# A change to a kernel

A Trainium2 kernel in raw Bass. Each change is traced through the code before it is run; then its result is given, and at the end why.

## The inputs

From the reference program:

~~~python
kernel_name = 'mk_decoder_postln_d1_seqx_r4_3b62a7'
~~~

The reference program's inputs, by name, type and shape:

~~~text
x: float32 [16, 256, 512]
ctx_2048: float32 [16, 256, 512]
L0_attn_Wq: float32 [3, 512, 512]
L0_attn_Wk: float32 [3, 512, 512]
L0_attn_Wv: float32 [3, 512, 512]
L0_attn_fc_w: float32 [512, 512]
L0_attn_fc_b: float32 [512]
L0_xattn_gamma: float32 []
L0_ffn_W_up: float32 [2048, 512]
L0_ffn_W_gate: float32 [2048, 512]
L0_ffn_W_down: float32 [512, 2048]
~~~

## The kernel

This version passes the check below. Parts that the changes do not touch are left out, as marked.

~~~python
from contextlib import ExitStack
import concourse.bass as bass
from concourse import mybir
F32 = mybir.dt.float32
F16 = mybir.dt.float16
ACT = mybir.ActivationFunctionType
ALU = mybir.AluOpType
AXX = mybir.AxisListType.X
RMAX = bass.bass_isa.ReduceOp.max
P = 128
EPS_LN = 1e-5
EPS_Q = 1e-8
class Signal:
    def __init__(self, sem, per, by=1):
        self.sem, self.per, self.by = sem, per, by
    def at(self, batch, count):
        return (batch * self.per + count) * self.by
def decoder_layer(nc, x, xT, ctx_n, ctx_t, wq, wk, wv, fcT, fcb, gamma, wu, wg, wd, out):
    B, N, E = x.shape
    H = wq.shape[0]
    F = wu.shape[1]
    KT = E // P
    MT = N // P
    DH = 32
    XH = N // DH
    HG = P // DH
    FT = F // P
    PAIRS = FT // 2
    assert (E, N, XH, PAIRS, H, MT, KT) == (512, 256, 8, 8, 3, 2, 4)
    TOP = 1024.0
    DOWN = 2.0 ** -14
    WTOP = 4096.0
    QS = 64.0
    KTOP = 4096.0
    MROW = 4096.0
    X2S = 32.0
    HS = 2.0 ** -13
    ESC = 1.0 / (DOWN * TOP ** 3 * E ** 0.5)
    ASC = 1.0 / (DOWN * WTOP * H * TOP ** 2)
    XSC = 1.0 / (QS * KTOP * DH ** 0.5)
    DSC = 1.0 / (HS * X2S * X2S)
    BLOCKS = [("G", 0, 0), ("G", 0, 1), ("G", 1, 0), ("G", 1, 1), ("S", 0, 0), ("G", 2, 0), ("G", 2, 1),
              ("S", 1, 0), ("S", 2, 0)] + [("V", h, m) for h in range(H) for m in range(MT)]
    GV = [j for j, b in enumerate(BLOCKS) if b[0] != "S"]
    SB = [j for j, b in enumerate(BLOCKS) if b[0] == "S"]
    NBLK = len(BLOCKS)
    NGV = len(GV)
    TILES = XH * KT
    GT = TILES // MT
    XT = (12, 14)
    S1_TURN = 12
    s1_of = {j: range(GT * j // S1_TURN, GT * (j + 1) // S1_TURN) if j < S1_TURN
             else range(*((0, 0) if j == S1_TURN else (GT + 2 * (j - S1_TURN) - 2, GT + 2 * (j - S1_TURN))))
             for j in range(NBLK)}
    S1_BLOCKS = s1_of[NBLK - 1].stop
    S1_SLOTS = (TILES - S1_BLOCKS) // HG
    assert S1_BLOCKS + HG * S1_SLOTS == TILES and S1_SLOTS < KT
    with ExitStack() as ctx:
        def sb(name, shape, dt):
            return ctx.enter_context(nc.sbuf_tensor(name, shape, dt))
        def signal(name, per, by=1):
            return Signal(ctx.enter_context(nc.semaphore(name)), per, by)
        bank = {n: ctx.enter_context(nc.psum_tensor("bank_" + n, [P, 512], F32))
                for n in ("L0", "L1", "S0", "S1", "U", "G", "O", "T")}
        L = [bank["L0"], bank["L1"]]
        S = [bank["S0"], bank["S1"]]
        BANK = ([bank["U"], bank["G"]] + L) * 4
        BANK = BANK[:NBLK] + [L[1], L[0]]
        T16 = bank["T"][:, :].bitcast(F16)
        def s1_bank(t):
            return S[1] if t >= S1_BLOCKS else S[t % 2]
        def s2_banks(ffn):
            return [S[0]] if ffn else [S[0], bank["U"], bank["G"]]
        A = sb("score_matrix", [P, 2, H, KT, E], F16)
        Bm = sb("value_matrix", [P, 2, H, KT, E], F16)
        Wu = sb("ternary_up", [P, KT, F], F16)
        Wg = sb("ternary_gate", [P, KT, F], F16)
        Wd = sb("ternary_down", [P, FT, E], F16)
        stage = sb("stage", [P, 1024], F32)
        xTs = sb("xT_split", [P, 2, KT, N], F16)
        xn = sb("x_rows", [P, MT, E], F32)
        work_a = sb("work_a", [P, 6144], F32)
        work_b = sb("work_b", [P, 6144], F32)
        work_c = sb("work_c", [P, 8192], F32)
        keys_t = sb("ctx_columns", [P, KT, N], F32)
        ksplit = sb("key_split", [P, 2, MT, E], F16)
        Gs = work_a[:, 0:2048].bitcast(F16).rearrange("p (b s k n) -> p b s k n", b=2, s=2, k=KT)
        Vs = work_a[:, 2048:5120].bitcast(F16).rearrange("p (s h m e) -> p s h m e", s=2, h=H, m=MT)
        we = work_a[:, 5120:6144].rearrange("p (b m n) -> p b m n", b=2, m=MT)
        den = work_a[:, 5120:5632]
        x1 = work_b[:, 0:1024].rearrange("p (m e) -> p m e", m=MT)
        hl = work_b[:, 1024:2048].bitcast(F16).rearrange("p (s m e) -> p s m e", s=2, m=MT)
        Qst = work_b[:, 2048:4096].bitcast(F16).rearrange("p (h e) -> p h e", h=XH)
        Kst = work_b[:, 4096:6144].bitcast(F16).rearrange("p (h e) -> p h e", h=XH)
        Pe = work_c[:, 0:2048].rearrange("p (v e) -> p v e", v=HG)
        Psum = work_c[:, 2048:4096].rearrange("p (v e) -> p v e", v=HG)
        x2 = work_c[:, 4096:5120].rearrange("p (m e) -> p m e", m=MT)
        x2T = work_c[:, 5120:6144].bitcast(F16).rearrange("p (s k n) -> p s k n", s=2, k=KT)
        hs = work_c[:, 6144:7168].bitcast(F16).rearrange("p (b s e n) -> p b s e n", b=2, s=2, e=2)
        th = work_c[:, 7168:8192].rearrange("p (b e) -> p b e", b=2)
        ws = sb("weight_split", [P, 2, H, MT, N], F16)
        fcb_b = sb("fcb_b", [P, E], F32)
        gam = sb("gam", [P, 1], F32)
        ones = sb("ones", [P, P], F32)
        id16 = sb("id16", [P, P], F16)
        id32 = sb("id32", [P, P], F32)
        mhalf = sb("mhalf", [P, MT], F32)
        eps = sb("eps", [P, MT], F32)
        nm = sb("neg_max_rows", [GT, MT, 2, P], F16)
        xmx = sb("cross_max", [P, TILES], F32)
        cm = sb("col_max", [P, H, MT], F32)
        nb = sb("exp_bias", [P, H, MT], F32)
        sm = sb("exp_sum", [P, H, MT], F32)
        rs = sb("exp_sum_inv", [P, H, MT], F32)
        r4 = sb("weight_scale", [P, H, MT], F32)
        bst = [sb(f"bn{r}", [P, MT, 6], F32) for r in range(3)]
        mv = [sb(f"mean_var{r}", [P, MT, 2], F32) for r in range(3)]
        ve = [sb(f"var_eps{r}", [P, MT], F32) for r in range(3)]
        rstd = [sb(f"rstd{r}", [P, MT], F32) for r in range(3)]
        sc = sb("scales", [P, 24], F32)
        (am_x, amr_x, inv_x, s_x, sq_x, esc, asc, am_c, amr_c, inv_c, s_c, xsc, c_esc, c_asc, am_w, amr_w,
         inv_w, s_w) = (sc[:, n:n + 1] for n in range(18))
        part = sb("abs_parts", [P, 3, 16], F32)
        tot = sb("abs_total", [P, 3], F32)
        wmax = sb("matrix_max", [P, 2, H], F32)
        mean_w = sb("weight_mean", [P, 3], F32)
        thr = sb("threshold", [P, 3], F32)
        nthr = sb("neg_threshold", [P, 3], F32)
        fsc = sb("ffn_scales", [P, 4], F32)
        half_u, gd, dsc = (fsc[:, n:n + 1] for n in range(3))
        wd_place = Wd[:, :, :].rearrange("p k e -> p (k e)").bitcast(F32)
        ring = [work_a[:, 0:2048], work_a[:, 2048:4096], work_a[:, 4096:6144],
                wd_place[:, 0:2048], wd_place[:, 2048:4096]]
        raw = [Bm[:, :, :, :, :].rearrange("p s h k e -> p (s h k e)").bitcast(F32), work_b[:, :]]
        stg = work_c[:, :].rearrange("p (c f) -> p c f", c=4)
        consts = signal("consts", 0)
        small_ld = signal("small_ld", 0, 16)
        w_ld = [signal(f"w_ld{n}", 0, 16) for n in range(5)]
        ab_mm = signal("ab_mm", 0)
        ab_ev = signal("ab_ev", 0)
        f_ld = [signal(f"f_ld{n}", 0, 16) for n in range(4)]
        f_abs = signal("f_abs", 0)
        f_tot = signal("f_tot", 0)
        f_mm = signal("f_mm", 0)
        prep = signal("prep", 0)
        am_w_rdy = signal("am_w_rdy", 0)
        amr_w_rdy = signal("amr_w_rdy", 0)
        sw_rdy = signal("sw_rdy", 0)
        ab_hi = signal("ab_hi", 0)
        ab_lo = signal("ab_lo", 0)
        quant = signal("quant", 0)
        krow = signal("krow", 0)
        xT_ld = signal("xT_ld", 1, 16)
        am_x_rdy = signal("am_x_rdy", 1)
        amr_x_rdy = signal("amr_x_rdy", 1)
        xs_step = signal("xs_step", 5)
        xT_hi = signal("xT_hi", 1)
        xT_lo = signal("xT_lo", 1)
        xn_ld = signal("xn_ld", 1, 16)
        xb_rdy = signal("xb_rdy", 1)
        l_mm = signal("l_mm", NBLK + MT)
        gv_hi = signal("gv_hi", NGV)
        gv_lo = signal("gv_lo", NGV)
        cmax = signal("cmax", H)
        bias_rdy = signal("bias_rdy", H)
        e_done = signal("e_done", H)
        sum_inv = signal("sum_inv", H)
        wsc_rdy = signal("wsc_rdy", H)
        w_hi = signal("w_hi", H)
        w_lo = signal("w_lo", H)
# ... lines 171 to 184 left out
        s1_mm = signal("s1_mm", TILES)
        s1_max = signal("s1_max", TILES)
# ... lines 187 to 221 left out
        def run_stages(eng, stage_of):
            flags = lambda i: (i < B, 1 <= i <= B, 2 <= i <= B + 1, i + 1 < B, i >= 3)
            for i in range(3):
                stage_of(i, *flags(i))
            with eng.Fori(3, B - 1) as i:
                stage_of(i, *flags(3))
            for i in range(B - 1, B + 3):
                stage_of(i, *flags(i))
        SEQ = [(wq, 0), (wk, 0), (wq, 1), (wk, 1), (wq, 2), (wk, 2), (fcT, None), (wv, 0), (wv, 1), (wv, 2)]
        SLOT = [0, 1, 2, 3, 4, 0, 1, 2, 3, 4]
        SLOT_READ = {5: KT, 6: KT, 7: 2 * KT, 8: 2 * KT, 9: 3 * KT}
        B_SPLIT = (2, 3, 4)
        F_SUM = (7, 18)
        ring_of = lambda n: ring[SLOT[n]]
        @block.sync
        def _(sp):
            sp.dma_start(fcb_b[:, :], fcb.partition_broadcast(P)).then_inc(small_ld.sem, 16)
            sp.dma_start(gam[:, :], gamma.partition_broadcast(P)).then_inc(small_ld.sem, 16)
            def load_w(n):
                w, h = SEQ[n]
                src = (w[h] if h is not None else w).rearrange("(k p) e -> p k e", p=P)
                if n in SLOT_READ:
                    sp.wait_ge(ab_mm.sem, ab_mm.at(0, SLOT_READ[n]))
                sp.dma_start(ring_of(n)[:, :].rearrange("p (k e) -> p k e", k=KT), src).then_inc(
                    w_ld[SLOT[n]].sem, 16)
            def load_f(m, c):
                src = [wu, wg, wd][m].rearrange("(k p) f -> p k f", p=P)
                sp.wait_ge(quant.sem, quant.at(0, 4 * (m - 1) + c + 1)) if m else None
                if m < 2:
                    sp.dma_start(stg[:, c, :], src[:, c, :]).then_inc(f_ld[c].sem, 16)
                else:
                    sp.dma_start(stg[:, c, :].rearrange("p (k e) -> p k e", e=E),
                                 src[:, 4 * c:4 * c + 4, :]).then_inc(f_ld[c].sem, 16)
# ... lines 255 to 316 left out
        def _(pool):
# ... lines 318 to 327 left out
            def all_max(rdy, done, dst, src, b, k=1):
                pool.wait_ge(rdy.sem, rdy.at(b, k))
                if not isinstance(b, int):
                    g.tensor_tensor(pause_c if rdy is am_c_rdy else pause_x, mhalf[:, 0:1], mhalf[:, 0:1],
                                    ALU.add)
                g.partition_all_reduce(dst, src, P, RMAX).then_inc(done.sem, 1)
            def rstd_of(r, b):
                pool.wait_ge(ln_ag[r].sem, ln_ag[r].at(b, MT))
                g.tensor_tensor(ve[r][:, :], mv[r][:, :, 1], eps[:, :], ALU.add).then_inc(ln_ve[r].sem, 1)
                pool.wait_ge(ln_ve[r].sem, ln_ve[r].at(b, 1))
                g.tensor_tensor(rstd[r][:, :], ve[r][:, :], mhalf[:, :], ALU.pow).then_inc(ln_rs[r].sem, 1)
# ... lines 339 to 345 left out
            def stages(i, att, cross, ffn, nxt, last_out):
                b, f = i - 1, i - 2
                def add_tiles(u):
                    lt, grp = u % KT, u // KT
                    for v in range(HG):
                        n = u * HG + v
                        pool.wait_ge(s2_exp.sem, s2_exp.at(b, n + 1))
                        if lt == 0:
                            if v == 0:
                                pool.wait_ge(den_mm.sem, den_mm.at(b, grp))
                            g.tensor_tensor(Psum[:, v, :], Pe[:, v, :], ones[:, 0:1].to_broadcast([P, E]),
                                            ALU.mult).then_inc(p_add.sem, 1)
                        else:
                            pool.wait_ge(p_add.sem, p_add.at(b, n - HG + 1))
                            g.tensor_tensor(Psum[:, v, :], Psum[:, v, :], Pe[:, v, :],
# ... lines 361 to 382 left out
        def _(act):
            a = nc.scalar
            def split_hi(dst, n, h):
                act.wait_ge(sw_rdy.sem, sw_rdy.at(0, n + 1))
                if n:
                    act.wait_ge(ab_lo.sem, ab_lo.at(0, H))
                a.activation(dst[:, 0, h].rearrange("p k e -> p (k e)"), raw[n][:, h * KT * E:(h + 1) * KT * E],
                             ACT.Copy, scale=s_w).then_inc(ab_hi.sem, 1)
            def xT_split_hi(b):
                act.wait_ge(xs_step.sem, xs_step.at(b, 3))
                a.activation(xTs[:, 0].rearrange("p k n -> p (k n)"), stage[:, :], ACT.Copy,
                             scale=s_x).then_inc(xT_hi.sem, 1)
# ... lines 395 to 402 left out
            def stages(i, att, cross, ffn, nxt, last_out):
                b, f = i - 1, i - 2
                def weight_hi(h):
                    act.wait_ge(wsc_rdy.sem, wsc_rdy.at(i, h + 1))
                    for m in range(MT):
                        last = a.activation(ws[:, 0, h, m, :], we[:, h % 2, m, :], ACT.Copy,
                                            scale=r4[:, h, m:m + 1])
                    last.then_inc(w_hi.sem, 1)
                for j, (kind, h, m) in enumerate(BLOCKS):
                    if isinstance(i, int) and i == 0 and j in B_SPLIT:
                        split_hi(Bm, 1, B_SPLIT.index(j))
                    if att:
                        act.wait_ge(l_mm.sem, l_mm.at(i, j + 1))
                        if kind == "S":
# ... lines 417 to 423 left out
                            last.then_inc(e_done.sem, 1)
                        else:
                            dst = (Gs[:, h % 2, 0, 2 * m:2 * m + 2, :].rearrange("p k n -> p (k n)")
                                   if kind == "G" else Vs[:, 0, h, m, :])
                            a.activation(dst, BANK[j][:, :], ACT.Copy, scale=DOWN).then_inc(gv_hi.sem, 1)
                        if j - 1 in SB:
                            weight_hi(SB.index(j - 1))
                    if ffn and j == 10:
                        act.wait_ge(x2_rdy.sem, x2_rdy.at(f, 1))
# ... lines 433 to 448 left out
                    if ffn and j in XT:
                        s = XT.index(j)
                        act.wait_ge(xt_mm.sem, xt_mm.at(f, s + 1))
                        a.activation(x2T[:, s].rearrange("p k n -> p (k n)"), T16, ACT.Copy).then_inc(
                            xt_ev.sem, 1)
                def exps(u, v):
                    n = u * HG + v
                    act.wait_ge(s2_mm.sem, s2_mm.at(b, n + 1))
                    if n >= HG:
                        act.wait_ge(p_add.sem, p_add.at(b, n - HG + 1))
                    banks = s2_banks(ffn)
                    a.activation(Pe[:, v, :], banks[n % len(banks)][:, :], ACT.Exp, scale=xsc).then_inc(s2_exp.sem, 1)
                def hidden_hi(u):
                    act.wait_ge(p_rdy.sem, p_rdy.at(f, u + 1))
                    a.activation(hs[:, u % 2, 0].rearrange("p e n -> p (e n)"), th[:, u % 2, :],
                                 ACT.Copy).then_inc(h_hi.sem, 1)
                if nxt and not cross:
                    act.wait_ge(l_mm.sem, l_mm.at(i, NBLK))
                    xT_split_hi(i + 1)
                for u in range(8):
                    if cross:
                        if u == 0:
                            act.wait_ge(xsc_rdy.sem, xsc_rdy.at(b, 1))
                        exps(u, 0)
                    if ffn and u:
                        hidden_hi(u - 1)
                    if cross:
                        exps(u, 1)
                    if ffn:
                        act.wait_ge(u_mm.sem, u_mm.at(f, u + 1))
                        a.activation(th[:, u % 2, :], bank["U"][:, :], ACT.Tanh, scale=half_u).then_inc(
                            th_rdy.sem, 1)
                    if cross:
                        exps(u, 2)
                        exps(u, 3)
                    if u == 2 and att:
                        act.wait_ge(x1_rdy.sem, x1_rdy.at(i, 1))
                        if ffn:
                            act.wait_ge(xt_mm.sem, xt_mm.at(f, 2))
                        a.activation(hl[:, 0].rearrange("p m e -> p (m e)"),
                                     xn[:, :, :].rearrange("p m e -> p (m e)"), ACT.Copy,
                                     scale=QS).then_inc(q_hi.sem, 1)
                    if u == 6 and nxt and cross:
                        xT_split_hi(i + 1)
                if ffn:
                    hidden_hi(PAIRS - 1)
            run_stages(act, stages)
        @block.tensor
        def _(pe):
            t_ = nc.tensor
            pe.wait_ge(consts.sem, consts.at(0, 7))
            def abs_sum(m):
                pe.wait_ge(f_tot.sem, f_tot.at(0, m + 1))
                t_.matmul(bank["O"][:, m:m + 1], ones[:, :], tot[:, m:m + 1], start=True,
                          stop=True).then_inc(f_mm.sem, 1)
            for t in range(2 * H * KT):
                h, et = t // KT % H, t % KT
                if t < H * KT:
                    nl, nr = 2 * h, 2 * h + 1
                else:
                    nl, nr = 7 + h, 6
                if et == 0:
                    for n in (nl, nr):
                        pe.wait_ge(w_ld[SLOT[n]].sem, w_ld[SLOT[n]].at(0, SLOT[:n + 1].count(SLOT[n])))
                if t >= 4:
                    pe.wait_ge(ab_ev.sem, ab_ev.at(0, t - 3))
                lhs = ring_of(nl).rearrange("p (k e) -> p k e", k=KT)
                rhs = ring_of(nr).rearrange("p (k e) -> p k e", k=KT)
                for k in range(KT):
                    last = t_.matmul(BANK[t % 4][:, :], lhs[:, k, et * P:(et + 1) * P], rhs[:, k, :],
                                     start=(k == 0), stop=(k == KT - 1))
                last.then_inc(ab_mm.sem, 1)
                if t in F_SUM:
                    abs_sum(F_SUM.index(t))
            def split_products(dst, terms, between=None):
                for n, (lhs, rhs) in enumerate(terms):
                    if between and n == len(terms) // 2:
                        between()
                    last = t_.matmul(dst, lhs, rhs, start=(n == 0), stop=(n == len(terms) - 1))
                return last
            PARTS = ((0, 0), (0, 1), (1, 0))
            def stages(i, att, cross, ffn, nxt, last_out):
                b, f = i - 1, i - 2
                def s1(t):
                    h, qt = t // KT, t % KT
                    if t % GT == 0:
                        grp = t // GT
                        pe.wait_ge(q_st[grp].sem, q_st[grp].at(b, 3 * HG))
                        pe.wait_ge(k_st[grp].sem, k_st[grp].at(b, 3 * HG))
                    if t == 0:
                        pe.wait_ge(s2_exp.sem, s2_exp.at(b - 1, TILES))
                        pe.wait_ge(s1_max.sem, s1_max.at(b - 1, TILES))
                    elif t >= S1_BLOCKS:
                        pe.wait_ge(s1_max.sem, s1_max.at(b, t))
                    elif t >= 2:
                        pe.wait_ge(s1_max.sem, s1_max.at(b, t - 1))
                    t_.matmul(s1_bank(t)[:, :], Qst[0:96, h, qt * P:(qt + 1) * P], Kst[0:96, h, :], start=True,
                              stop=True).then_inc(s1_mm.sem, 1)
                def max_rows(grp):
                    pe.wait_ge(s1_max.sem, s1_max.at(b, GT * (grp + 1)))
                    if ffn:
                        pe.wait_ge(xt_ev.sem, xt_ev.at(f, grp + 1))
                    t_.transpose(bank["T"][0:GT, 0:P], xmx[:, GT * grp:GT * (grp + 1)],
                                 id32[:, :]).then_inc(nt_mm.sem, 1)
                def denom(batch, grp):
                    pe.wait_ge(p_add.sem, p_add.at(batch, (grp + 1) * GT))
                    pe.wait_ge(nm_lo.sem, nm_lo.at(batch, MT))
                    for v in range(HG):
                        last = t_.matmul(bank["T"][v * DH:(v + 1) * DH, :], ones[:, 0:DH], Psum[:, v, :],
                                         start=True, stop=True, skip_group_check=True)
                    last.then_inc(den_mm.sem, 1)
                for j, (kind, h, m) in enumerate(BLOCKS):
                    pend = list(s1_of.get(j, ())) if cross else []
                    def s1_next():
                        if pend:
                            s1(pend.pop(0))
                    if att:
                        bk = BANK[j]
                        if j == 0:
                            pe.wait_ge(xT_lo.sem, xT_lo.at(i, 1))
                            if isinstance(i, int) and i == 0:
                                pe.wait_ge(ab_lo.sem, ab_lo.at(0, H))
                                pe.wait_ge(ab_ev.sem, ab_ev.at(0, 2 * H * KT))
                        if kind == "V" and isinstance(i, int) and i == 0:
                            pe.wait_ge(ab_lo.sem, ab_lo.at(0, H + h + 1))
                        if j < 2:
                            if ffn:
                                rdy = (t_rdy, p_rdy)[j]
                                pe.wait_ge(rdy.sem, rdy.at(f - 1, PAIRS))
                        elif j < 4:
                            if ffn:
                                pe.wait_ge(y3_rdy.sem, y3_rdy.at(f - 1, MT))
                            pe.wait_ge(y1_rdy.sem, y1_rdy.at(i - 1, MT))
                        elif (j - 4) in SB:
                            pe.wait_ge(e_done.sem, e_done.at(i, SB.index(j - 4) + 1))
                        else:
                            pe.wait_ge(gv_lo.sem, gv_lo.at(i, GV.index(j - 4) + 1))
                        if kind == "G":
                            for c in range(2):
                                cols = slice((2 * m + c) * P, (2 * m + c + 1) * P)
                                last = split_products(bk[:, c * N:(c + 1) * N], [
                                    (A[:, pl, h, k, cols], xTs[:, pr, k, :]) for pl, pr in PARTS for k in range(KT)])
                                if c == 0:
                                    s1_next()
                        elif kind == "S":
                            pe.wait_ge(gv_lo.sem, gv_lo.at(i, GV.index(BLOCKS.index(("G", h, 1))) + 1))
                            for c in range(MT):
                                last = split_products(bk[:, c * N:(c + 1) * N], [
                                    (xTs[:, pl, k, c * P:(c + 1) * P], Gs[:, h % 2, pr, k, :])
                                    for pl, pr in PARTS for k in range(KT)])
                                if c == 0:
                                    s1_next()
                        else:
                            last = split_products(bk[:, :], [
                                (xTs[:, pl, k, m * P:(m + 1) * P], Bm[:, pr, h, k, :])
                                for pl, pr in PARTS for k in range(KT)], s1_next)
                        last.then_inc(l_mm.sem, 1)
                    while pend:
                        s1_next()
                    if isinstance(i, int) and i == 0 and j == 12:
                        abs_sum(2)
                    if ffn and j == 0:
                        denom(f, 1)
                    if cross and j == S1_TURN + 1:
                        max_rows(0)
                    if ffn and j in XT:
                        s = XT.index(j)
                        rdy = (x2_hi, x2_lo)[s]
                        pe.wait_ge(rdy.sem, rdy.at(f, 1))
                        if s == 0:
                            pe.wait_ge(den_inv.sem, den_inv.at(f, 2 * MT))
                        else:
                            pe.wait_ge(xt_ev.sem, xt_ev.at(f, 1))
                            if cross:
                                pe.wait_ge(nm_lo.sem, nm_lo.at(b, 1))
                        for k in range(KT):
                            for mt in range(MT):
                                c0 = k * N + mt * P
                                last = t_.transpose(T16[:, c0:c0 + P], hl[:, s, mt, k * P:(k + 1) * P], id16[:, :])
                        last.then_inc(xt_mm.sem, 1)
                if att:
                    pe.wait_ge(w_lo.sem, w_lo.at(i, H))
                    pe.wait_ge(gv_lo.sem, gv_lo.at(i, NGV - 1))
                    for n in range(MT):
                        j = NBLK + n
                        for h in range(H):
                            for m in range(MT):
                                if (h, m) == (H - 1, MT - 1):
                                    pe.wait_ge(gv_lo.sem, gv_lo.at(i, NGV))
                                for pl, pr in PARTS:
                                    last = t_.matmul(BANK[j][:, :], ws[:, pl, h, m, n * P:(n + 1) * P],
                                                     Vs[:, pr, h, m, :], start=(h == m == pl == pr == 0),
                                                     stop=(h == H - 1 and m == MT - 1 and pl == 1))
                        last.then_inc(l_mm.sem, 1)
                def s2(u, v):
                    n = u * HG + v
                    h, lt = HG * (u // KT) + v, u % KT
                    if n % GT == 0:
                        pe.wait_ge(nm_st.sem, nm_st.at(b, 2 * (n // GT + 1)))
                        pe.wait_ge(krow.sem, krow.at(0, 1))
                    banks = s2_banks(ffn)
                    if n >= len(banks):
                        pe.wait_ge(s2_exp.sem, s2_exp.at(b, n + 1 - len(banks)))
                    if n == 0:
                        pe.wait_ge(s1_max.sem, s1_max.at(b, S1_BLOCKS))
                    t_.matmul(banks[n % len(banks)][:, :], Kst[0:98, h, lt * P:(lt + 1) * P], Qst[0:98, h, :], start=True,
                              stop=True).then_inc(s2_mm.sem, 1)
                def hidden(u, W, dst, done, free):
                    for e in range(2):
                        v = 2 * (dst is bank["G"]) + e
                        if ffn:
                            if e == 0:
                                pe.wait_ge(free.sem, free.at(f, u))
                            cols = slice((2 * u + e) * P, (2 * u + e + 1) * P)
                        for s in range(2):
# ... lines 664 to 671 left out
                            if cross and s == 1 and u < S1_SLOTS:
                                s1(S1_BLOCKS + HG * u + v)
                def down(u):
                    pe.wait_ge(h_lo.sem, h_lo.at(f, u + 1))
# ... lines 676 to 686 left out
                def pv(u):
                    grp, lt = u // KT, u % KT
                    if u == 0:
                        pe.wait_ge(ct_ld.sem, ct_ld.at(b, 1))
                    if lt == 0:
                        pe.wait_ge(o_read.sem, o_read.at(b, grp))
                    pe.wait_ge(s2_exp.sem, s2_exp.at(b, HG * (u + 1)))
                    for v in range(HG):
                        c0 = grp * P + v * DH
                        last = t_.matmul(bank["O"][v * DH:(v + 1) * DH, :], keys_t[:, lt, c0:c0 + DH], Pe[:, v, :],
                                         start=(lt == 0), stop=(lt == KT - 1), skip_group_check=True)
                    last.then_inc(pv_mm.sem, 1)
# ... lines 699 to 715 left out
        def _(dve):
            v_ = nc.vector
            steps = [0]
            def step(ins):
                steps[0] += 1
                ins.then_inc(prep.sem, 1)
                dve.wait_ge(prep.sem, prep.at(0, steps[0]))
            def x_absmax(b):
                dve.wait_ge(xT_ld.sem, xT_ld.at(b, 1))
                v_.tensor_reduce(am_x, stage[:, :], AXX, ALU.max, apply_absolute_value=True).then_inc(
                    am_x_rdy.sem, 1)
            def x_scales(b):
                dve.wait_ge(amr_x_rdy.sem, amr_x_rdy.at(b, 1))
                v_.tensor_scalar(amr_x, amr_x, 1e-30, None, ALU.max).then_inc(xs_step.sem, 1)
                dve.wait_ge(xs_step.sem, xs_step.at(b, 1))
                v_.reciprocal(inv_x, amr_x).then_inc(xs_step.sem, 1)
                dve.wait_ge(xs_step.sem, xs_step.at(b, 2))
                v_.tensor_scalar(s_x, inv_x, TOP, None, ALU.mult).then_inc(xs_step.sem, 1)
            def x_scales_back():
                v_.scalar_tensor_tensor(esc, amr_x, amr_x, c_esc, ALU.mult, ALU.mult).then_inc(xs_step.sem, 1)
                v_.tensor_tensor(asc, amr_x, c_asc, ALU.mult).then_inc(xs_step.sem, 1)
            def x_lo(b):
                dve.wait_ge(xT_hi.sem, xT_hi.at(b, 1))
                v_.scalar_tensor_tensor(xTs[:, 1].rearrange("p k n -> p (k n)"), stage[:, :], s_x,
                                        xTs[:, 0].rearrange("p k n -> p (k n)"), ALU.mult,
                                        ALU.subtract).then_inc(xT_lo.sem, 1)
            def matrix_part(n, h):
                dve.wait_ge(ab_ev.sem, ab_ev.at(0, (n * H + h + 1) * KT))
                return v_.tensor_reduce(wmax[:, n, h:h + 1], raw[n][:, h * KT * E:(h + 1) * KT * E], AXX, ALU.max,
                                        apply_absolute_value=True)
            def matrix_max(n):
                for h in range(2 * (1 - n), H):
                    last = matrix_part(n, h)
                step(last)
                v_.tensor_reduce(am_w, wmax[:, n, :], AXX, ALU.max).then_inc(am_w_rdy.sem, 1)
            def matrix_scale(n, back, const):
                dve.wait_ge(amr_w_rdy.sem, amr_w_rdy.at(0, n + 1))
                step(v_.tensor_scalar(amr_w, amr_w, 1e-30, None, ALU.max))
                step(v_.reciprocal(inv_w, amr_w))
                step(v_.tensor_scalar(back, amr_w, const, None, ALU.mult))
                v_.tensor_scalar(s_w, inv_w, TOP, None, ALU.mult).then_inc(sw_rdy.sem, 1)
            def matrix_lo(dst, n, h):
                dve.wait_ge(ab_hi.sem, ab_hi.at(0, n * H + h + 1))
                v_.scalar_tensor_tensor(dst[:, 1, h].rearrange("p k e -> p (k e)"),
                                        raw[n][:, h * KT * E:(h + 1) * KT * E], s_w,
                                        dst[:, 0, h].rearrange("p k e -> p (k e)"), ALU.mult,
                                        ALU.subtract).then_inc(ab_lo.sem, 1)
            def abs_part(m, c):
                dve.wait_ge(f_ld[c].sem, f_ld[c].at(0, m + 1))
                return v_.tensor_reduce(part[:, m, 4 * c:4 * c + 4],
                                        stg[:, c, :].rearrange("p (q e) -> p q e", e=E), AXX, ALU.add,
                                        apply_absolute_value=True)
            def abs_total(m):
                v_.tensor_reduce(tot[:, m:m + 1], part[:, m, :], AXX, ALU.add).then_inc(f_tot.sem, 1)
            def threshold(m):
                dve.wait_ge(f_mm.sem, f_mm.at(0, m + 1))
                step(v_.tensor_scalar(mean_w[:, m:m + 1], bank["O"][:, m:m + 1], 1.0 / (E * F), EPS_Q, ALU.mult,
                                      ALU.add))
                step(v_.tensor_scalar(thr[:, m:m + 1], mean_w[:, m:m + 1], 0.5, None, ALU.mult))
                step(v_.tensor_scalar(nthr[:, m:m + 1], mean_w[:, m:m + 1], -0.5, None, ALU.mult))
            def quantize(m, c):
                W = [Wu, Wg, Wd][m]
                dst = W[:, c, :] if m < 2 else W[:, 4 * c:4 * c + 4, :].rearrange("p k e -> p (k e)")
                step(v_.tensor_scalar(dst, stg[:, c, :], nthr[:, m:m + 1], None, ALU.is_lt))
                v_.scalar_tensor_tensor(dst, stg[:, c, :], thr[:, m:m + 1], dst, ALU.is_gt,
                                        ALU.subtract).then_inc(quant.sem, 1)
            def ln_stats(r, b, src, m):
                v_.bn_stats(bst[r][:, m, :], src[:, m, :]).then_inc(ln_st[r].sem, 1)
                if m == MT - 1:
                    dve.wait_ge(ln_st[r].sem, ln_st[r].at(b, MT))
                    v_.memset(pause, 0.0)
                    for n in range(MT):
                        v_.bn_aggr(mv[r][:, n, :], bst[r][:, n, :]).then_inc(ln_ag[r].sem, 1)
            def ln_apply(r, b, dst, src):
                dve.wait_ge(ln_rs[r].sem, ln_rs[r].at(b, 1))
                for m in range(MT):
                    last = v_.tensor_scalar(dst[:, m, :], src[:, m, :], mv[r][:, m, 0:1], rstd[r][:, m:m + 1],
                                            ALU.subtract, ALU.mult)
                return last
            x_absmax(0)
            for m in range(2):
                for c in range(4):
                    last = abs_part(m, c)
                step(last)
                abs_total(m)
                if m == 0:
                    matrix_part(0, 0)
                threshold(m)
                for c in range(4):
                    quantize(m, c)
                    if m == 0 and c == 1:
                        matrix_part(0, 1)
                if m == 0:
                    x_scales(0)
                    matrix_max(0)
                    matrix_scale(0, c_esc, ESC)
                    x_lo(0)
                    for h in range(H):
                        matrix_lo(A, 0, h)
            matrix_max(1)
            dve.wait_ge(small_ld.sem, small_ld.at(0, 2))
            def beside_first(j):
                if j == 0:
                    matrix_scale(1, c_asc, ASC)
                    x_scales_back()
                if j - 1 in B_SPLIT:
                    matrix_lo(Bm, 1, B_SPLIT.index(j - 1))
                if j in (7, 8, 9, 10):
                    last = abs_part(2, j - 7)
                    if j == 10:
                        step(last)
                        abs_total(2)
                if j == 13:
                    threshold(2)
                    step(v_.tensor_scalar(half_u, mean_w[:, 0:1], 0.5 / X2S, None, ALU.mult))
                    step(v_.tensor_tensor(gd, mean_w[:, 1:2], mean_w[:, 2:3], ALU.mult))
                    step(v_.tensor_scalar(gd, gd, mean_w[:, 0:1], DSC, ALU.mult, ALU.mult))
            def stages(i, att, cross, ffn, nxt, last_out):
                b, f = i - 1, i - 2
                def weight_scale(h):
                    dve.wait_ge(e_done.sem, e_done.at(i, h + 1))
                    v_.reciprocal(rs[:, h, :], sm[:, h, :]).then_inc(sum_inv.sem, 1)
                    dve.wait_ge(sum_inv.sem, sum_inv.at(i, h + 1))
                    v_.tensor_scalar(r4[:, h, :], rs[:, h, :], WTOP, None, ALU.mult).then_inc(wsc_rdy.sem, 1)
                def weight_lo(h):
                    dve.wait_ge(w_hi.sem, w_hi.at(i, h + 1))
                    for m in range(MT):
                        last = v_.scalar_tensor_tensor(ws[:, 1, h, m, :], we[:, h % 2, m, :], r4[:, h, m:m + 1],
                                                       ws[:, 0, h, m, :], ALU.mult, ALU.subtract)
                    last.then_inc(w_lo.sem, 1)
                def cross_max(t):
                    dve.wait_ge(s1_mm.sem, s1_mm.at(b, t + 1))
                    v_.tensor_reduce(xmx[:, t:t + 1], s1_bank(t)[:, :], AXX, ALU.max).then_inc(s1_max.sem, 1)
                def neg_max(grp):
                    dve.wait_ge(nt_mm.sem, nt_mm.at(b, grp + 1))
                    dve.wait_ge(nm_st.sem, nm_st.at(b - 1, 2 * MT))
                    v_.tensor_scalar(nm[:, grp, 0, :], bank["T"][0:GT, 0:P], -1.0 / MROW, None,
                                     ALU.mult).then_inc(nm_hi.sem, 1)
                    dve.wait_ge(nm_hi.sem, nm_hi.at(b, grp + 1))
                    v_.scalar_tensor_tensor(nm[:, grp, 1, :], bank["T"][0:GT, 0:P], -1.0 / MROW,
                                            nm[:, grp, 0, :], ALU.mult, ALU.subtract).then_inc(nm_lo.sem, 1)
                def cross_inv(batch, grp, half):
                    cols = slice(half * E // 2, (half + 1) * E // 2)
                    dve.wait_ge(den_mm.sem, den_mm.at(batch, grp + 1))
                    v_.reciprocal(den[:, cols], bank["T"][:, cols]).then_inc(den_inv.sem, 1)
                def cross_out(batch, grp):
                    dve.wait_ge(den_inv.sem, den_inv.at(batch, 2 * (grp + 1)))
                    dve.wait_ge(pv_mm.sem, pv_mm.at(batch, KT * (grp + 1)))
                    v_.tensor_tensor(den, bank["O"][:, :], den, ALU.mult).then_inc(o_read.sem, 1)
                    dve.wait_ge(o_read.sem, o_read.at(batch, grp + 1))
                    if grp == 0:
                        dve.wait_ge(x1_copy.sem, x1_copy.at(batch, 1))
                    v_.scalar_tensor_tensor(x1[:, grp, :], den, gam[:, 0:1], x1[:, grp, :], ALU.mult,
                                            ALU.add).then_inc(y2_rdy.sem, 1)
                for j, (kind, h, m) in enumerate(BLOCKS):
                    if cross:
                        for t in s1_of[j][:1]:
                            cross_max(t)
                    if att:
                        bk = BANK[j]
                        if kind == "S":
                            dve.wait_ge(l_mm.sem, l_mm.at(i, j + 1))
                            v_.tensor_reduce(cm[:, h, :], bk[:, :].rearrange("p (m n) -> p m n", m=MT), AXX,
                                             ALU.max).then_inc(cmax.sem, 1)
                            dve.wait_ge(cmax.sem, cmax.at(i, h + 1))
                            v_.tensor_scalar(nb[:, h, :], cm[:, h, :], esc, -1.0, ALU.mult,
                                             ALU.mult).then_inc(bias_rdy.sem, 1)
                        else:
                            dve.wait_ge(gv_hi.sem, gv_hi.at(i, GV.index(j) + 1))
                            hi, lo = ([Gs[:, h % 2, s, 2 * m:2 * m + 2, :].rearrange("p k n -> p (k n)")
                                       for s in range(2)] if kind == "G" else [Vs[:, s, h, m, :] for s in range(2)])
                            v_.scalar_tensor_tensor(lo, bk[:, :], DOWN, hi, ALU.mult,
                                                    ALU.subtract).then_inc(gv_lo.sem, 1)
                        if j - 1 in SB:
                            weight_scale(SB.index(j - 1))
                        if j - 2 in SB:
                            weight_lo(SB.index(j - 2))
                    if cross:
                        for t in s1_of[j][1:]:
                            cross_max(t)
                    if isinstance(i, int) and i == 0:
                        beside_first(j)
                    if isinstance(i, int) and i == 1 and j in (1, 3, 6, 8):
                        quantize(2, (1, 3, 6, 8).index(j))
                    if ffn and j in (1, 2):
                        cross_inv(f, 1, j - 1)
                    if ffn and j == 3:
                        cross_out(f, 1)
                    if last_out and j in (0, 5):
                        ln_stats(2, i - 3, x2, j // 5)
                    if last_out and j == 7:
                        ln_apply(2, i - 3, x2, x2).then_inc(out_rdy.sem, 1)
                    if ffn and j in (6, 7):
                        dve.wait_ge(y2_rdy.sem, y2_rdy.at(f, MT))
                        ln_stats(1, f, x1, j - 6)
                    if cross and j == 6:
                        dve.wait_ge(s2_exp.sem, s2_exp.at(b - 1, TILES))
                        v_.tensor_scalar(xsc, amr_c, XSC, None, ALU.mult).then_inc(xsc_rdy.sem, 1)
                    if att and j == 8:
                        dve.wait_ge(c_ld.sem, c_ld.at(i, 1))
                        v_.tensor_reduce(am_c, stage[:, :], AXX, ALU.max, apply_absolute_value=True).then_inc(
                            am_c_rdy.sem, 1)
                    if ffn and j == 10:
                        dve.wait_ge(out_st.sem, out_st.at(f - 1, 1))
                        ln_apply(1, f, x2, x1).then_inc(x2_rdy.sem, 1)
                    if att and j == 10:
                        dve.wait_ge(amr_c_rdy.sem, amr_c_rdy.at(i, 1))
                        v_.tensor_scalar(amr_c, amr_c, 1e-30, None, ALU.max).then_inc(cs_step.sem, 1)
                        dve.wait_ge(cs_step.sem, cs_step.at(i, 1))
                        v_.reciprocal(inv_c, amr_c).then_inc(cs_step.sem, 1)
                        dve.wait_ge(cs_step.sem, cs_step.at(i, 2))
                        v_.tensor_scalar(s_c, inv_c, KTOP, None, ALU.mult).then_inc(cs_step.sem, 1)
                    if ffn and j == 11:
                        dve.wait_ge(x2_hi.sem, x2_hi.at(f, 1))
                        v_.scalar_tensor_tensor(hl[:, 1], x2[:, :, :], X2S, hl[:, 0], ALU.mult,
                                                ALU.subtract).then_inc(x2_lo.sem, 1)
                    if cross and j == S1_TURN + 1:
                        neg_max(0)
                    if att and j == 13:
                        dve.wait_ge(k_hi.sem, k_hi.at(i, 1))
                        v_.scalar_tensor_tensor(ksplit[:, 1].rearrange("p m e -> p (m e)"), stage[:, :], s_c,
                                                ksplit[:, 0].rearrange("p m e -> p (m e)"), ALU.mult,
                                                ALU.subtract).then_inc(k_lo.sem, 1)
                if nxt and not cross:
                    x_absmax(i + 1)
                    x_scales(i + 1)
                    x_lo(i + 1)
                if att:
                    dve.wait_ge(xb_rdy.sem, xb_rdy.at(i, 1))
                    for n in range(MT):
                        dve.wait_ge(l_mm.sem, l_mm.at(i, NBLK + n + 1))
                        v_.scalar_tensor_tensor(xn[:, n, :], BANK[NBLK + n][:, :], asc, xn[:, n, :], ALU.mult,
                                                ALU.add).then_inc(y1_rdy.sem, 1)
                if nxt and not cross:
                    dve.wait_ge(y1_rdy.sem, y1_rdy.at(i, MT))
                    x_scales_back()
                def pair_t(u):
                    dve.wait_ge(th_rdy.sem, th_rdy.at(f, u + 1))
                    v_.scalar_tensor_tensor(th[:, u % 2, :], th[:, u % 2, :], 1.0, bank["U"][:, :], ALU.add,
                                            ALU.mult).then_inc(t_rdy.sem, 1)
                def pair_lo(u):
                    dve.wait_ge(h_hi.sem, h_hi.at(f, u + 1))
                    v_.tensor_tensor(hs[:, u % 2, 1].rearrange("p e n -> p (e n)"), th[:, u % 2, :],
                                     hs[:, u % 2, 0].rearrange("p e n -> p (e n)"),
                                     ALU.subtract).then_inc(h_lo.sem, 1)
                def pair_p(u):
                    dve.wait_ge(g_mm.sem, g_mm.at(f, u + 1))
                    dve.wait_ge(t_rdy.sem, t_rdy.at(f, u + 1))
                    v_.scalar_tensor_tensor(th[:, u % 2, :], th[:, u % 2, :], HS / 2, bank["G"][:, :], ALU.mult,
                                            ALU.mult).then_inc(p_rdy.sem, 1)
                for u in range(8):
                    def maxes(*tiles):
                        if cross and u < S1_SLOTS:
                            for v in tiles:
                                cross_max(S1_BLOCKS + HG * u + v)
                    maxes(0, 1)
                    if u == KT and cross:
                        cross_inv(b, 0, 0)
                    if ffn and u:
                        pair_lo(u - 1)
                    if ffn:
                        pair_t(u)
                    if u == KT and cross:
                        cross_inv(b, 0, 1)
                        cross_out(b, 0)
                    maxes(2, 3)
                    if ffn:
                        pair_p(u)
                    if u < MT and att:
                        dve.wait_ge(y1_rdy.sem, y1_rdy.at(i, MT))
                        ln_stats(0, i, xn, u)
                    if u == 2 and att:
                        ln_apply(0, i, xn, xn).then_inc(x1_rdy.sem, 1)
                    if u == S1_SLOTS - 1 and cross:
                        neg_max(1)
                    if u == 3 and att:
                        dve.wait_ge(q_hi.sem, q_hi.at(i, 1))
                        v_.scalar_tensor_tensor(hl[:, 1], xn[:, :, :], QS, hl[:, 0], ALU.mult,
                                                ALU.subtract).then_inc(q_lo.sem, 1)
                    if u == 4 and nxt and cross:
                        x_absmax(i + 1)
                    if u == 5 and nxt and cross:
                        x_scales(i + 1)
                        x_scales_back()
# ... lines 1000 to 1009 left out
def kernel(x, ctx_2048, L0_attn_Wq, L0_attn_Wk, L0_attn_Wv, L0_attn_fc_w, L0_attn_fc_b, L0_xattn_gamma,
# ... lines 1011 to 1025 left out
    args = [nc.dram_tensor("in_" + n, a.shape, mybir.dt.from_np(a.dtype), kind="ExternalInput").ap()
            for n, a in arrays.items()]
    result = nc.dram_tensor("result", x.shape, F32, kind="ExternalOutput").ap()
    decoder_layer(nc, *args, result)
    r = run_bass_kernel_spmd(nc, [{"in_" + n: a for n, a in arrays.items()}], core_ids=[0])
    return r.results[0]["result"]
~~~

## The check

Each version is built for the chip and then run in the instruction-level simulator with its race detector on. The run must end, and the outputs must be finite and agree with the reference within bounds. A version can fail by a data race, a semaphore race, a deadlock, NaN or inf, wrong values, a read of memory that it has not written, or a refusal by the build. The simulator fills memory that was never written with NaN and refuses most reads of bytes that still belong to an earlier tile.

## Change 1, to the kernel above

~~~diff
--- before.py
+++ after.py
@@ -67,6 +67,11 @@
         BANK = ([bank["U"], bank["G"]] + L) * 4
         BANK = BANK[:NBLK] + [L[1], L[0]]
         T16 = bank["T"][:, :].bitcast(F16)
+        def s1_tiles(i, j):
+            if isinstance(i, int) and i == 1:
+                late = NBLK - S1_BLOCKS // 2
+                return range(2 * (j - late), 2 * (j - late + 1)) if j >= late else range(0)
+            return s1_of[j]
         def s1_bank(t):
             return S[1] if t >= S1_BLOCKS else S[t % 2]
         def s2_banks(ffn):
@@ -558,7 +563,7 @@
                                          start=True, stop=True, skip_group_check=True)
                     last.then_inc(den_mm.sem, 1)
                 for j, (kind, h, m) in enumerate(BLOCKS):
-                    pend = list(s1_of.get(j, ())) if cross else []
+                    pend = list(s1_tiles(i, j)) if cross else []
                     def s1_next():
                         if pend:
                             s1(pend.pop(0))
@@ -869,7 +874,7 @@
                                             ALU.add).then_inc(y2_rdy.sem, 1)
                 for j, (kind, h, m) in enumerate(BLOCKS):
                     if cross:
-                        for t in s1_of[j][:1]:
+                        for t in s1_tiles(i, j)[:1]:
                             cross_max(t)
                     if att:
                         bk = BANK[j]
@@ -891,12 +896,12 @@
                         if j - 2 in SB:
                             weight_lo(SB.index(j - 2))
                     if cross:
-                        for t in s1_of[j][1:]:
+                        for t in s1_tiles(i, j)[1:]:
                             cross_max(t)
                     if isinstance(i, int) and i == 0:
                         beside_first(j)
-                    if isinstance(i, int) and i == 1 and j in (1, 3, 6, 8):
-                        quantize(2, (1, 3, 6, 8).index(j))
+                    if isinstance(i, int) and i == 1 and j < 4:
+                        quantize(2, j)
                     if ffn and j in (1, 2):
                         cross_inv(f, 1, j - 1)
                     if ffn and j == 3:
~~~

### Trace

**Step 1. The hunks.**
- Hunk 1 adds `s1_tiles(i, j)`. For the Python integer `i == 1` it gives two tiles per block from block `late` on, and otherwise `s1_of[j]`. It is pure build-time arithmetic.
- Hunk 2: PE's `pend` comes from `s1_tiles(i, j)`. It touches the issue place of `s1(t)`, banks S0/S1, and `s1_mm`, `s1_max`, `q_st`, `k_st`.
- Hunk 3: DVE's leading `cross_max` uses the same function (`xmx`, `s1_max`).
- Hunk 4: DVE's trailing `cross_max` likewise; `quantize(2, c)` in stage 1 moves from blocks 1, 3, 6, 8 to 0, 1, 2, 3. It touches `stg` (work_c), `Wd`, `prep`, `quant`.

**Step 2. Does the new map cover the same tiles?** NBLK = 9 + 6 = 15, TILES = 32, GT = 16. The old map gives tiles 0..15 over blocks 0..11, none in 12, 16 and 17 in 13, 18 and 19 in 14; so S1_BLOCKS = 20 and S1_SLOTS = 3. The new one has late = 15 - 10 = 5: block 5 gives 0, 1; block 9 gives 8, 9; block 12 gives 14, 15; block 13 gives 16, 17; block 14 gives 18, 19. Blocks 0..4 give `range(0)`. That is 20 tiles, each once, in ascending order. Blocks 13 and 14 are identical in both maps. Slices `[:1]` and `[1:]` of a range are legal, and an empty one yields nothing.

**Step 3. Do PE and DVE agree in every stage?** `run_stages` passes integers 0, 1, 2, then the loop variable, then integers from B-1. The two callers both use `s1_tiles` under `cross`, so stage 1 (batch b = 0) differs on both sides alike. A symbolic `i` fails the `isinstance` test and gets `s1_of[j]`. Tile order is unchanged, hence the counts in `s1_mm.at(b, t + 1)` and `s1_max` keep their meaning.

**Step 4. First trip, block 5 of stage 1: can tile 0 start?** `s1(0)` waits `q_st[0]` and `k_st[0]` at (0, 12), and `s2_exp.at(-1, 32)` = 0, likewise `s1_max`. The previous place was block 0, so PE could already obtain these before block 1; nothing that PE blocks 1..4 produce was needed for them. PE block 5 is a G block (2, 0): its first half is issued, then `s1_next()` issues tile 0, the second half follows, `l_mm` is raised, and tile 1 follows through `while pend`. Tile 1 has t < 2, so it waits on no maximum and writes S1, while tile 0 writes S0.

DVE block 5: `cross_max(0)` waits `s1_mm` 1, which PE reaches before finishing block 5. Then comes `gv_lo` for block 5, then `weight_scale(0)`, which waits `e_done` from the S block at j = 4, needing only PE block 4 and DVE's `bias_rdy` there. Finally `cross_max(1)`. Does ACT close a loop? At block 5 it issues `gv_hi` first, then `weight_hi(0)`, which waits `wsc_rdy` from DVE's `weight_scale(0)`; DVE needs `gv_hi` before that. The chain runs forward.

**Step 5. Middle trip, the S blocks 7 and 8, now with two tiles each.** Block 7: tiles 4, 5. `s1(4)` waits `s1_max` 3 (tile 2, DVE start of block 6). `s1(5)` waits `s1_max` 4, that is tile 3, at the tail of DVE block 6. That tail needs `gv_lo` of block 6 and `weight_lo(0)`, both resting on PE work up to block 6.

PE block 8 begins by waiting `e_done` 1 (S at block 4, since 8 - 4 = 4) and, by the S branch, `gv_lo` for block 6. ACT's `e_done` 1 belongs to block 4, and DVE can deliver `gv_lo`: block 6's `cross_max(2)` and `cross_max(3)` were fed in PE block 6. DVE block 7 needs tile 4 (mid PE block 7), `l_mm` 8, then tile 5, issued before PE block 8. DVE block 8 has `weight_scale(1)`, on `e_done` 2, after its own `bias_rdy` for S block 8; ACT's `e_done` 2 belongs to block 7. Nothing points ahead, so the added pairs do not lock.

**Step 6. Last trip, blocks 12 to 14.** Could `max_rows(0)` starve? Tiles 14 and 15 are issued in PE block 12 and reduced in DVE block 12. In block 13 PE issues 16 and 17 (17 itself waits `s1_max` 16), then `max_rows(0)` waits `s1_max` 16. DVE runs `cross_max(17)` and then `neg_max(0)` on `nt_mm`. Columns 0..15 of `xmx` are all written by then. `s1(16)` waits `q_st[1]`, `k_st[1]` as in its old place, block 13.

**Step 7. PSUM conflicts on S0/S1.** Each tile t ≥ 2 waits `s1_max` t - 1, so tile t - 2's read of the same bank has finished; the Trainium skill's PSUM page requires two engines to be kept apart per bank and quadrant, and this wait does so. Stage 1 has ffn false, so `s2` uses S0, U, G. `s2(0)` waits `s1_max` 20, which comes from `cross_max(19)` at DVE's tail of block 14, after `gv_lo` of blocks 12 (U) and 13 (G). That tail is where it was before. Tiles 20 and up use S1 and wait `s1_max` t, unchanged.

**Step 8. Do earlier quantizations read ready inputs?** `quantize(2, c)` reads `stg[:, c, :]`, `nthr` and `thr` column 2. In stage 0 `abs_part(2, c)` at blocks 7..10 waited `f_ld[c]` at 3, and `threshold(2)` at block 13 closes each value with `step(...)`. Both precede stage 1 on DVE, with completion waits on `prep`. The in-place second operation follows a `step`, hence the read of `dst` follows the landed write.

**Step 9. Is `Wd` free at block 0 of stage 1?** Its bytes were ring slots 3 and 4 (`wd_place`), last loaded with n = 8, 9. `matrix_max(1)` waited `ab_ev` (3 + 3) × 4 = 24 on DVE before any stage, the evacuation of the last product. The evacuator's lines are left out, but PE also waits `ab_ev` 24 before stage 0's first block, and DVE's stage-0 results depend on it. The move from block 1 to 0 crosses no writer of these bytes.

**Step 10. Who else owns work_c?** Chunk 0 is `Pe`, chunk 1 `Psum`, chunks 2 and 3 `x2`, `x2T`, `hs`, `th`. `exps` of stage 1 follows `s2_mm`, which follows `s1_max` 20, after all four quantizations; `Psum` is written after `s2_exp`, and `x2`, `x2T`, `hs` and `th` belong to ffn, from stage 2. Moving reads earlier only widens these gaps. `quant` rises 9..12 from DVE alone; a consumer hidden in `down` or `hidden` can only be satisfied sooner. `prep` values are counted in trace order, and no other `step` lies in stage 1, so 1:1 waits stay matched.

**Step 11. Left-out lines.** Parts of `add_tiles`, `down`, `hidden` and the SP code are unseen; any wait there on `s1_max` sees the same totals per batch, 32. No deciding line is among them on the printed evidence.

**Step 12. Weighing.** No fault was found. The riskiest new access is DVE's `cross_max` paired with the doubled tiles beside the S blocks; `pe.wait_ge(s1_max.sem, s1_max.at(b, t - 1))` closes the bank reuse, and the order of blocks keeps it acyclic. The forecast is a pass.

Verdict before the run: it passes the check (chance of passing: 94 in 100).

### Result

The version passed the check.

## Why change 1 passed

A near version failed with a data race:

~~~text
PsumBankConflict: PSUM bank conflict (core 0): PE WRITE(bank_S1) and the earlier DVE READ(bank_S1) both use PSUM bank 3, partitions 0-31, and nothing orders them: the earlier instruction is DVE instruction #192 and engine PE is only synchronized with DVE instructions through #191.
Prior Instruction I-7599 : DVE TensorReduce wait:S[s1_mm]>=22 out=[dt.float32@cross_max_set+21:[[32, 128], [1, 1]]] in=[dt.float32@bank_S1_set:[[512, 128], [1, 512]]] op=AluOpType.max axis=AxisListType.X  update:S[s1_max]++1
[cut]
~~~

From that version to this one:

~~~diff
--- before.py
+++ after.py
@@ -70,5 +70,6 @@
         def s1_tiles(i, j):
             if isinstance(i, int) and i == 1:
-                return range(2 * (j - 5) + (j == 14), 2 * (j - 4) + (j >= 13) + (j == 14)) if j >= 5 else range(0)
+                late = NBLK - S1_BLOCKS // 2
+                return range(2 * (j - late), 2 * (j - late + 1)) if j >= late else range(0)
             return s1_of[j]
         def s1_bank(t):
~~~

The new map could most easily have broken at the hand-over from the block loop to the later slots. `s1_tiles` with `late = NBLK - S1_BLOCKS // 2` = 5 gives two tiles in each of blocks 5 to 14, so 0 to 19, ending exactly at `S1_BLOCKS` = 20. The printed line `s1(S1_BLOCKS + HG * u + v)` then starts at 20, and every tile runs once.

The near version's range gave 16, 17, 18 in block 13 and 19, 20, 21 in block 14. The slots issued 20 and 21 again. The repeated `s1(20)` waits only `s1_max` 20, already met, which does not cover the block loop's `cross_max(21)`, a read of S1.

The message fits: the reader waits `s1_mm` >= 22 and writes `cross_max` column 21. PE is ordered only through DVE #191, likely `cross_max(20)`, whose count 21 the first `s1(21)` waited for. The PE instruction is cut off, so the pair is likely rather than named.

The deciding rule is in the code: `s1_max` counts reductions, so a wait for t proves earlier reads finished only if tiles run once, in order. The message and the Trainium skill's PSUM page both require ordering two engines in one bank and quadrant.

The trace in hindsight. The forecast was right. Step 2 decided it: its recount to 20 tiles, each once, ending at `S1_BLOCKS`, is exactly what the near version broke. Step 7 added that tiles from 20 on use S1 and wait `s1_max` t.



Step 4's claim about what `e_done` needs, and so Step 5's on `e_done` 2, rested on ACT lines left out. Step 9's evacuator was left out too, as it said, and Step 11 judged unseen lines. The pass settles these doubts for the simulator; nothing was run on a chip.

To carry over. When work is remapped between two loops that share a running count, check that the first loop's last index meets the second's first with no overlap, because a count wait on a repeated index is already satisfied.
